# A change to a kernel

A Trainium2 kernel in raw Bass. Each change is traced through the code before it is run; then its result is given, and at the end why.

## The inputs

From the reference program:

~~~python
kernel_name = 'mk_prb_d1_jaxref_r4_c1c510'
~~~

The reference program's inputs, by name, type and shape:

~~~text
L0_attn_x: float32 [4, 512, 512]
L0_attn_ln1_g: float32 [512]
L0_attn_ln1_b: float32 [512]
L0_attn_ln2_g: float32 [512]
L0_attn_ln2_b: float32 [512]
L0_attn_tm_g: float32 [512]
L0_attn_tm_b: float32 [512]
L0_attn_time_decay: float32 [512]
L0_attn_time_first: float32 [512]
L0_attn_Wk: float32 [512, 512]
L0_attn_Wv: float32 [512, 512]
L0_attn_Wr: float32 [512, 512]
L0_attn_Wo: float32 [512, 512]
L0_attn_bo: float32 [512]
L0_attn_cm_g: float32 [512]
L0_attn_cm_b: float32 [512]
L0_attn_Wck: float32 [512, 2048]
L0_attn_Wcv: float32 [2048, 512]
L0_attn_Wcr: float32 [512, 512]
L0_ffn_Wq: float32 [512, 512]
L0_ffn_Wk: float32 [512, 512]
L0_ffn_Wv: float32 [512, 512]
L0_ffn_Wo: float32 [512, 512]
L0_ffn_w_ln1: float32 [512]
L0_ffn_w_ln2: float32 [512]
L0_ffn_Wr: float32 [8, 512]
L0_ffn_Wg: float32 [8, 1024, 512]
L0_ffn_Wu: float32 [8, 1024, 512]
L0_ffn_Wd: float32 [8, 512, 1024]
~~~

## The kernel

This version passes the check below. Parts that the changes do not touch are left out, as marked.

~~~python
from contextlib import ExitStack
import concourse.bass as bass
from concourse import mybir
F32 = mybir.dt.float32
F32R = mybir.dt.float32r
BF16 = mybir.dt.bfloat16
ALU = mybir.AluOpType
ACT = mybir.ActivationFunctionType
AX = mybir.AxisListType
P = 128
B, S, H = 4, 512, 512
TT = S // P
# ... lines 13 to 15 left out
I_CM = 2048
# ... lines 17 to 44 left out
def time_mix_phase(nc, psum, ident, d):
# ... lines 46 to 49 left out
    with ExitStack() as ctx:
        def sb(name, shape, dt=F32):
            return ctx.enter_context(nc.sbuf_tensor("tm_" + name, shape, dt))
        def sem(name):
            signals.append(nc.alloc_semaphore(name="tm_" + name))
            return signals[-1]
# ... lines 56 to 71 left out
        x_in = sb("x_in", [P, TT, H])
        xn = sb("xn", [P, TT, H])
        t1 = sb("t1", [P, TT, H])
        xT = sb("xT", [P, HC, S + 2])
        x_hi = sb("x_hi", [P, HC, S], F32R)
        x_lo = sb("x_lo", [P, HC, S], F32R)
        mix = sb("mix", [P, HC, S])
        m_hi = sb("m_hi", [P, HC, S], F32R)
        m_lo = sb("m_lo", [P, HC, S], F32R)
        x2 = sb("x2", [P, TT, H])
        xc_hi = sb("xc_hi", [P, HC, S], F32R)
        xc_lo = sb("xc_lo", [P, HC, S], F32R)
        vmix = sb("vmix", [P, HC])
        A, C = 0, 1
        stats = sb("stats", [P, 2, TT, 6])
        mv = sb("mv", [P, 2, TT, 2])
        rstd = sb("rstd", [P, 2, TT])
        nmr = sb("nmr", [P, 2, TT])
        var_eps = sb("var_eps", [P, 2, TT])
        spare = sb("spare", [P, 8])
        minus_half = sb("minus_half", [P, TT])
        const_in = sem("const_in")
        w_in = sem("w_in")
        w_hi_ready = sem("w_hi_ready")
        w_lo_ready = sem("w_lo_ready")
        consts_ready = sem("consts_ready")
        steps_ready = sem("steps_ready")
        x_loaded = sem("x_loaded")
        stat = [sem("stat_a"), sem("stat_c")]
        rstd_ready = [sem("rstd_a_ready"), sem("rstd_c_ready")]
        xn_ready = sem("xn_ready")
        norm_ready = [sem("norm_a_ready"), sem("norm_c_ready")]
        x_turned = sem("x_turned")
        xc_turned = sem("xc_turned")
        x_split = sem("x_split")
        x_lo_ready = sem("x_lo_ready")
        mix_step = sem("mix_step")
        m_hi_ready = sem("m_hi_ready")
        m_lo_ready = sem("m_lo_ready")
        v_done = sem("v_done")
        vmix_step = sem("vmix_step")
        r_done = sem("r_done")
        r_ready = sem("r_ready")
        res_loaded = sem("res_loaded")
        x2_step = sem("x2_step")
        xc_hi_ready = sem("xc_hi_ready")
        xc_lo_ready = sem("xc_lo_ready")
        rc_done = sem("rc_done")
# ... lines 120 to 125 stand in the diff
        CONSTS = HC + 2
        R = TT + 1
        tokens = "(j p) h -> p j h"
        block = ctx.enter_context(nc.Block())
        @block.sync
        def _(sp):
            def load_x(b):
                sp.dma_start(x_in[:, :, :], d["x"][b].rearrange(tokens, p=P)).then_inc(x_loaded, 16)
            def xn_rows_out(b):
                sp.wait_ge(xn_ready, b * TT + TT)
                sp.dma_start(d["xn"][b].rearrange(tokens, p=P), xn[:, :, :]).then_inc(xn_out, 16)
            def xc_halves_out(b):
                sp.wait_ge(xc_hi_ready, b * HC + HC)
                sp.dma_start(d["xc_hi"][b], xc_hi[:, :, :].bitcast(F32)).then_inc(xc_out, 16)
                sp.wait_ge(xc_lo_ready, b * HC + HC)
                sp.dma_start(d["xc_lo"][b], xc_lo[:, :, :].bitcast(F32)).then_inc(xc_out, 16)
            def sequence(b, before, more, more2):
                sp.wait_ge(xn_out, b * 16 + 16)
                sp.dma_start(xn_res[:, :, :], d["xn"][b].rearrange(tokens, p=P)).then_inc(res_loaded, 16)
                if more:
# ... lines 146 to 153 stand in the diff
            sp.dma_start(vecs[:, :, :], d["vecs"]).then_inc(const_in, 16)
            for n in range(4):
                sp.dma_start(rows[:, n, :], d["rows"][n:n + 1, :].partition_broadcast(P)).then_inc(const_in, 16)
            sp.dma_start(bo_row[:, :], d["rows"][4:5, :]).then_inc(const_in, 16)
            for n in range(3):
                sp.dma_start(w_stage[:, n, :], d["w_tm"][n]).then_inc(w_in, 16)
            sp.dma_start(wo[:, :, :], d["w_tm"][3].rearrange("p (k n) -> p k n", k=HC)).then_inc(res_loaded, 16)
            xn_rows_out(0)
            load_x(1)
            sp.wait_ge(res_loaded, 16)
            sp.wait_ge(consts_ready, CONSTS)
            sp.wait_ge(w_lo_ready, 3)
            sequence(0, False, True, True)
            with sp.Fori(1, B - 2) as b:
                sequence(b, True, True, True)
            sequence(B - 2, True, True, False)
            sequence(B - 1, True, False, False)
# ... lines 171 to 177 stand in the diff
        def _(pool):
            pool.iota(steps_left[:, :], [[-1, S]], base=S - 1, channel_multiplier=0,
                      allow_small_or_imprecise_dtypes=True).then_inc(steps_ready, 1)
            pool.memset(minus_half[:, :], -0.5).then_inc(steps_ready, 1)
            pool.wait_ge(steps_ready, 2)
            def inverse_root(chain, at):
                pool.wait_ge(stat[chain], at + 2 * TT + 1)
                pool.tensor_tensor(rstd[:, chain, :], var_eps[:, chain, :], minus_half[:, :],
                                   ALU.pow).then_inc(rstd_ready[chain], 1)
            def low(dst, src, hi, hi_ready, first, step, ready):
                for c in range(HC):
                    pool.wait_ge(hi_ready, first + step * (c + 1))
                    pool.tensor_tensor(dst[:, c, :], src(c), hi[:, c, :].bitcast(F32), ALU.subtract).then_inc(ready, 1)
            def low_x(b):
                low(x_lo, lambda c: xT[:, c, 1:S + 1], x_hi, x_split, b * 2 * HC, 2, x_lo_ready)
            def low_mix(b):
# ... lines 194 to 201 stand in the diff
                if before:
                    inverse_root(C, (b - 1) * STATS_C + MOMENTS + AFFINE)
                if more:
                    inverse_root(A, (b + 1) * STATS_A + MOMENTS)
                    inverse_root(A, (b + 1) * STATS_A + 2 * MOMENTS + AFFINE)
                if before:
                    low_xc(b - 1, xcT)
                if more:
                    low_x(b + 1)
                    low_mix(b + 1)
            inverse_root(A, 0)
            inverse_root(A, MOMENTS)
            inverse_root(A, 2 * MOMENTS + AFFINE)
            low_x(0)
            low_mix(0)
            sequence(0, False, True)
# ... lines 218 to 226 stand in the diff
                act.wait_ge(stat[chain], at + MOMENTS)
                for j in range(TT):
                    act.activation(dst[:, j, :], src[:, j, :], ACT.Identity, bias=nmr[:, chain, j:j + 1],
                                   scale=rstd[:, chain, j:j + 1]).then_inc(ready, 1)
            def norm_x(b):
                normed(xn, x_in, A, b * STATS_A, xn_ready)
            def norm_x1(b):
                normed(t1, t1, A, b * STATS_A + 2 * MOMENTS + AFFINE, norm_ready[A])
            def norm_x2(b):
                normed(t2, t2, C, b * STATS_C + MOMENTS + AFFINE, norm_ready[C])
            def split_x(b):
                for c in range(HC):
                    act.wait_ge(x_turned, b * HC + c + 1)
                    act.activation(xT[:, c, 1:S + 1], psum[c][:, :], ACT.Identity, bias=vecs[:, V_TMB, c:c + 1],
                                   scale=vecs[:, V_TMG, c:c + 1]).then_inc(x_split, 1)
                    act.activation(x_hi[:, c, :], psum[c][:, :], ACT.Identity, bias=vecs[:, V_TMB, c:c + 1],
                                   scale=vecs[:, V_TMG, c:c + 1]).then_inc(x_split, 1)
            def split_xc(b, xcT):
                act.wait_ge(xc_out, b * 32 + 32)
                for c in range(HC):
                    act.wait_ge(xc_turned, b * HC + c + 1)
                    act.activation(xcT[:, c, :], psum[HC + c][:, :], ACT.Identity, bias=vecs[:, V_CMB, c:c + 1],
                                   scale=vecs[:, V_CMG, c:c + 1])
                    act.activation(xc_hi[:, c, :], psum[HC + c][:, :], ACT.Identity, bias=vecs[:, V_CMB, c:c + 1],
                                   scale=vecs[:, V_CMG, c:c + 1]).then_inc(xc_hi_ready, 1)
            def high_mix(b):
                for c in range(HC):
                    act.wait_ge(mix_step, b * 2 * HC + 2 * c + 2)
                    act.activation(m_hi[:, c, :], mix[:, c, :], ACT.Copy).then_inc(m_hi_ready, 1)
            def gate_r(b, before):
                if before:
                    act.wait_ge(x2_out, b * 16)
                for j in range(TT):
                    act.wait_ge(r_done, b * R + j + 1)
                    act.activation(x2[:, j, :], psum[HC + j][:, :], ACT.Sigmoid).then_inc(r_ready, 1)
            def gate_rc(b, rc, last=False):
                for j in range(TT):
                    act.wait_ge(rc_done, b * TT + j + 1)
                    act.activation(rc[:, j, :], psum[HC + j][:, :], ACT.Sigmoid).then_inc(rc_ready, 1)
                    if last:
                        act.wait_ge(rc_ready, b * TT + TT + j + 1)
                        act.dma_start(d["rc"][b][j * P:(j + 1) * P, :], rc[:, j, :]).then_inc(rc_out, 16)
                if not last:
                    act.wait_ge(rc_ready, b * TT + 2 * TT)
                    act.dma_start(d["rc"][b].rearrange(tokens, p=P), rc[:, :, :]).then_inc(rc_out, 16)
            def sequence(b, before, more):
                if more:
                    norm_x(b + 1)
                if before:
                    norm_x2(b - 1)
                gate_r(b, before)
                if before:
# ... lines 279 to 283 left out
                if before:
# ... lines 285 to 306 left out
        def _(dve):
# ... lines 308 to 330 left out
            def first_moments_x(b, before):
                dve.wait_ge(x_loaded, b * 16 + 16)
                if before:
                    dve.wait_ge(xn_out, b * 16)
                moments(A, x_in, b * STATS_A, LN_EPS)
            def norm_xn(b):
                at = b * STATS_A + MOMENTS
                dve.wait_ge(xn_ready, b * TT + TT)
                moments(A, xn, at, LN12_EPS)
                scales(A, at, b * 3 + 1)
                affine_norm(A, t1, xn, R_G1, R_B1, at + MOMENTS)
                moments(A, t1, at + MOMENTS + AFFINE, LN12_EPS)
                scales(A, at + MOMENTS + AFFINE, b * 3 + 2)
            def first_moments_x2(b):
                moments(C, x2, b * STATS_C, LN12_EPS)
            def norm_x2(b):
                at = b * STATS_C
                scales(C, at, b * 2)
                affine_norm(C, t2, x2, R_G2, R_B2, at + MOMENTS)
# ... lines 350 to 358 left out
            def time_sums(b, before):
# ... lines 360 to 366 left out
                if before:
# ... lines 368 to 370 left out
            def residual(b):
                dve.wait_ge(r_done, b * R + R)
                for j in range(TT):
                    dve.wait_ge(r_ready, b * TT + j + 1)
                    dve.tensor_tensor(x2[:, j, :], x2[:, j, :], psum[0][:, :], ALU.mult).then_inc(x2_step, 1)
                dve.wait_ge(res_loaded, b * 16 + 32)
                for j in range(TT):
                    dve.wait_ge(x2_step, b * 2 * TT + j + 1)
                    dve.tensor_tensor(x2[:, j, :], x2[:, j, :], xn_res[:, j, :], ALU.add).then_inc(x2_step, 1)
                dve.wait_ge(x2_step, b * 2 * TT + 2 * TT)
            def sequence(b, before, more, more2):
                if more:
                    scales(A, (b + 1) * STATS_A, (b + 1) * 3)
                if before:
                    norm_x2(b - 1)
                time_sums(b, before)
                if before:
# ... lines 388 to 427 left out
        def _(pe):
# ... lines 429 to 466 left out
            def rc(b):
                pe.wait_ge(xc_lo_ready, b * HC + HC)
                by_token(2, xc_hi, xc_lo, rc_done)
            def sequence(b, before, more):
                if before:
# ... lines 472 to 475 left out
                if before:
                    pe.wait_ge(r_ready, b * TT + TT)
                    turn_xc(b - 1)
                if more:
                    pe.wait_ge(x2_step, b * 2 * TT + TT)
                    turn_x(b + 1)
                if before:
                    rc(b - 1)
# ... lines 484 to 496 left out
            rc(B - 1)
    nc.clear_and_free_semaphores(signals)
    nc.all_engine_barrier()
class Router:
    MEMBER, SLOTS, DONE = 1, 38 + E, 50 + E
    MASKS, CONSTS = 5, 10
    def __init__(self, nc, ctx, routing):
        def sb(nm, shape, dt=F32):
            return ctx.enter_context(nc.sbuf_tensor("rt_" + nm, shape, dt))
# ... lines 506 to 513 left out
        self.before = sb("before", [P, P], BF16)
# ... lines 515 to 554 left out
        def sem(nm):
            return ctx.enter_context(self.nc.semaphore("rt_" + nm))
# ... lines 557 to 562 left out
    def masks_on_pool(self, pool):
# ... lines 564 to 570 left out
        pool.affine_select(out=self.before[:, :], in_=self.ones[:, :], compare_op=ALU.is_gt, fill=0.0, base=0,
# ... lines 572 to 580 left out
    def on_pe(self, pe):
# ... lines 582 to 584 left out
        pe.matmul(self.rank_bank[:, 0:T_ALL * E], lhsT=self.before[:, :], rhs=member, start=True,
# ... lines 586 to 705 left out
def heads_phase(nc, psum, ident, causal, routing, first_tile, route, d):
# ... lines 707 to 716 left out
    DEEP = 4
    CHUNKS = I_CM // (DEEP * P)
# ... lines 719 to 726 left out
    PT_COLS = sum(T_COLS)
# ... lines 728 to 737 left out
        middle = 93 * min(max(s - LAG, 0), N - LAG) // (N - LAG)
        late = 2 * max(s - N, 0)
        return early + middle + late
    def step_of(k):
        for s in range(STEPS):
            if k < pieces_before(s + 1):
                return s
        return STEPS
    order, fresh, slices = [], [], []
    def lay_out():
        placed = 0
        for m in range(DEEP):
            slices.append(("up", 0, 0, m))
        for n in range(B * CHUNKS):
            b, c = divmod(n, CHUNKS)
            downs = [("down", b, c, m) for m in range(DEEP)]
            block = []
            for m in range(DEEP):
                block.append(("up", b, c, m))
                here = len(order) + len(block)
                if m < DEEP - 1 and placed < B and step_of(here) >= HEADS * placed + FIRST_PROJ:
                    cut = m + 1
                    for i in range(cut):
                        mine = [("proj", placed, 0, q) for q in range(DEEP) if q * cut // DEEP == i]
                        fresh.append([len(slices) + q for q in range(len(mine))])
                        slices.extend(mine)
                    for i in range(DEEP):
                        block.append(("proj", placed, 0, i))
                        fresh.append([])
                    rest = DEEP - cut
                    for i in range(rest):
                        mine = [downs[q] for q in range(DEEP) if q * rest // DEEP == i]
                        fresh.append([len(slices) + q for q in range(len(mine))])
                        slices.extend(mine)
                    placed += 1
            if len(block) == DEEP:
                for m in range(DEEP):
                    fresh.append([len(slices)])
                    slices.append(downs[m])
            for m in range(DEEP):
                block.append(downs[m])
                if n + 1 < B * CHUNKS:
                    fresh.append([len(slices)])
                    slices.append(("up", *divmod(n + 1, CHUNKS), m))
                else:
                    fresh.append([])
            order.extend(block)
        assert placed == B and len(fresh) == len(order) == B * 2 * DEEP * CHUNKS + B * TT
    lay_out()
# ... lines 787 to 793 stand in the diff
    assert proj_at[B - 1] == pieces_before(STEPS)
    square_at, scale_at, turn_at, logits_at = {}, {}, {}, {}
    choose_at, odds_at, weigh_at = {}, {}, {}
    for b in range(B):
        k0 = proj_at[b]
        slow = 2 if b < B - 1 else 1
        for j in range(TT):
            square_at[k0 + 1 + j] = b, j
            scale_at[k0 + 2 + slow * j] = b, j
            turn_at[k0 + 3 + slow * j] = b, j
            logits_at[k0 + 4 + slow * j] = b, j
        end = k0 + 4 + slow * (TT - 1)
        choose_at[end] = b
        odds_at[end + 1] = b
        weigh_at[end + 2] = b
    count_at = max(weigh_at)
    TAIL = proj_at[B - 1]
    def turn_bank(b, j):
        return psum[7] if b < B - 1 else psum[1 + j % 3]
    def logits_cols(b, j):
        return psum[7][:, 0:E] if b < B - 1 else psum[7][:, j * E:(j + 1) * E]
    with ExitStack() as ctx:
        def sb(name, shape, dt=F32):
            return ctx.enter_context(nc.sbuf_tensor("hd_" + name, shape, dt))
        def sem(name):
            return ctx.enter_context(nc.semaphore("hd_" + name))
        qk = sb("qk", [P, SLOTS, 2, S], F32R)
        q2, k2 = qk[:, :, 0, :], qk[:, :, 1, :]
        v_raw = sb("v_raw", [P, 2, TT, PAIR])
        v_hi = sb("v_hi", [P, V_SLOTS, TT, V_HI_COLS], F32R)
        v_lo = sb("v_lo", [P, V_SLOTS, TT, V_LO_COLS], F32R)
        with ExitStack() as same:
            p_full, o, relu, a = (same.enter_context(nc.sbuf_tensor("hd_" + n, shape, F32)) for n, shape in (
                ("p_full", [P, 2, PT_COLS]), ("o", [P, O_SLOTS, S]), ("relu", [P, DEEP, S]), ("a", [P, DEEP, S])))
        p_lo = sb("p_lo", [P, 2, PT_COLS], F32R)
        o_lo = sb("o_lo", [P, O_SLOTS, S], F32R)
        a_hi = sb("a_hi", [P, DEEP, S], F32R)
        a_lo = sb("a_lo", [P, DEEP, S], F32R)
        p_hi = sb("p_hi", [P, 2, PT_COLS], F32R)
        sums_rec = sb("sums_rec", [PAIR, S])
        max_rows = sb("max_rows", [SET, S], F32R)
        row_max = sb("row_max", [P, TT, 2 * SET])
        masked = sb("masked", [P, 2, S], BF16)
        o_hi = sb("o_hi", [P, O_SLOTS, S], F32R)
        raw = sb("raw", [P, RAW, S])
        up_hi = sb("up_hi", [P, DEEP, HC, P], F32R)
        up_lo = sb("up_lo", [P, DEEP, HC, P], F32R)
        down_hi = sb("down_hi", [P, DEEP, H], F32R)
# ... lines 842 to 863 left out
        odds = sb("odds", [P, TT])
        odds1 = sb("odds1", [P, TT])
        routes = sb("routes", [P, B, ROUTE])
        route.use(ctx, psum[2], psum[3], routes)
        consts_ready = sem("consts_ready")
        const_in = sem("const_in")
        slot_in = [sem(f"slot_in{n}") for n in range(SLOTS)]
        v_in = [sem(f"v_in{n}") for n in range(2)]
        v_hi_ready = sem("v_hi_ready")
        v_lo_ready = sem("v_lo_ready")
        scores_done = sem("scores_done")
        max_step = sem("max_step")
        max_turned = sem("max_turned")
        max_rows_ready = sem("max_rows_ready")
        max_in = sem("max_in")
        turned_done = sem("turned_done")
        exp_ready = sem("exp_ready")
        cut_ready = sem("cut_ready")
        p_hi_ready = sem("p_hi_ready")
        p_lo_ready = sem("p_lo_ready")
        heads_done = sem("heads_done")
        rec_ready = sem("rec_ready")
        o_ready = sem("o_ready")
        o_hi_ready = sem("o_hi_ready")
        o_lo_ready = sem("o_lo_ready")
        raw_in = [sem(f"raw_in{n}") for n in range(RAW)]
        w_hi_ready = sem("w_hi_ready")
        w_lo_ready = sem("w_lo_ready")
        x_zero = sem("x_zero")
        x_in = sem("x_in")
        up_done = sem("up_done")
        relu_ready = sem("relu_ready")
        a_full = sem("a_full")
        a_hi_ready = sem("a_hi_ready")
        a_lo_ready = sem("a_lo_ready")
        sum_done = sem("sum_done")
        sum_taken = sem("sum_taken")
        gate_in = [sem(f"gate_in{n}") for n in range(2)]
        gated = sem("gated")
        xn_in = sem("xn_in")
        sq_ready = sem("sq_ready")
        mean_ready = sem("mean_ready")
        rstd_ready = sem("rstd_ready")
        norm_ready = sem("norm_ready")
        rows_out = [sem(f"rows_out{n}") for n in range(2)]
        rows_turned = sem("rows_turned")
        xT_ready = sem("xT_ready")
        logits_done = sem("logits_done")
# ... lines 912 to 918 stand in the diff
        sent = sem("sent")
        first_in = sem("first_in")
        first_rows = sem("first_rows")
        CONSTS = 6
        S_BANK, T_BANK = psum[0:2], psum[2:4]
        o_bank, misc_bank = psum[4], psum[7]
        def up_bank(k):
            return psum[4] if k >= TAIL and ups_before[k] % 2 else psum[5]
        def sum_bank(k):
            return psum[0] if k >= TAIL and sums_before[k] % 2 else psum[6]
        tokens = "(j p) h -> p j h"
        x_cols = slice(2, S + 2)
        def pieces(s):
            return range(pieces_before(s), pieces_before(s + 1))
        block = ctx.enter_context(nc.Block())
        @block.sync
        def _(sp):
            def load_slice(w):
                kind, b, c, m = slices[w]
                src = {"up": d["w_up"][c * DEEP + m], "down": d["w_dn"][c * DEEP + m],
                       "proj": d["w_o"][m]}[kind]
                sp.dma_start(raw[:, w % RAW, :], src).then_inc(raw_in[w % RAW], 16)
            def load_slot(g):
                b, c, part = feature_rows(g)
                sp.dma_start(qk[0:STACK, g % SLOTS, :, :].bitcast(F32), d["qk"][b, part, :, c]).then_inc(slot_in[g % SLOTS], 16)
            def load_v(p):
                b, half, c = pair_cols(p)
                cols = slice(c * P + half * PAIR, c * P + half * PAIR + PAIR)
                sp.dma_start(v_raw[:, p % 2, :, :], d["v"][b][:, :, cols]).then_inc(v_in[p % 2], 16)
            def load_mix(b):
                sp.dma_start(x_hi[:, :, x_cols].bitcast(F32), d["xc_hi"][b]).then_inc(x_in, 16)
                sp.dma_start(x_lo[:, :, x_cols].bitcast(F32), d["xc_lo"][b]).then_inc(x_in, 16)
            def load_xn(b):
                sp.dma_start(xp[:, :, :], d["xn"][b].rearrange(tokens, p=P)).then_inc(xn_in, 16)
            def load_gate(b, j):
                n = b * TT + j
                sp.dma_start(gate[:, n % 2, :], d["rc"][b, j * P:(j + 1) * P, :]).then_inc(gate_in[n % 2], 16)
            load_slice(0)
            load_slot(0)
            load_slice(1)
            load_mix(0)
            load_slice(2)
            load_slice(3)
            load_slot(1)
            load_slice(4)
            load_slice(5)
            for w in range(DEEP):
                sp.wait_ge(w_lo_ready, w + 1)
                load_slice(w + RAW)
                load_slot(w + 2)
            sp.dma_start(vecs[:, :, :], d["vecs"]).then_inc(const_in, 16)
            sp.dma_start(wr[:, :, :], d["w_r"]).then_inc(const_in, 16)
            for g in range(DEEP + 2, SLOTS):
                load_slot(g)
            load_v(0)
            load_v(1)
# ... lines 975 to 983 stand in the diff
                        sp.wait_ge(w_lo_ready, w + 1)
                        load_slice(w + RAW)
                kind, b, c, m = order[k]
                if kind == "up" and c == CHUNKS - 1 and m == DEEP - 1 and b + 1 < B:
                    sp.wait_ge(up_done, ups_before[k] + 1)
                    load_mix(b + 1)
                if kind == "down" and c == CHUNKS - 1 and b * TT + m + 2 < B * TT:
                    sp.wait_ge(gated, b * TT + m + 1)
                    load_gate(*divmod(b * TT + m + 2, TT))
            for s in range(STEPS):
                for k in pieces(s):
                    follow(k)
                if SLOTS <= s + 3 < N:
                    sp.wait_ge(turned_done, 3 * (s + 3 - SLOTS) + 3)
                    load_slot(s + 3)
                if s % 2 == 0 and 2 <= s // 2 - 1 < N // 2:
                    sp.wait_ge(v_lo_ready, s // 2 - 2)
                    load_v(s // 2 - 1)
                if s % HEADS == 0 and 2 * HEADS <= s:
                    b = s // HEADS - 1
                    sp.wait_ge(norm_ready, b * TT)
                    sp.wait_ge(added, 16 * adds_before[proj_at[b - 1] + TT])
                    load_xn(b)
            for k in range(TAIL, PIECES):
                follow(k)
                if k == proj_at[B - 1] + TT:
                    sp.wait_ge(turned_done, 3 * N)
                    sp.dma_start(first_tile[2][:, :, :], d["vecs"]).then_inc(first_in, 16)
            sp.wait_ge(sent, B * 32 * TT)
            sp.dma_start(routing[0][:, :, :], d["table"].rearrange("(p s) w -> p s w", p=P)).then_inc(table_in, 16)
            sp.wait_ge(route.step, route.DONE)
            e = sp.value_load(routing[1][0:1, 0:1], min_val=0, max_val=E - 1)
# ... lines 1016 to 1022 stand in the diff
        def _(pool):
            pool.memset(v_hi[:, :, :, :].bitcast(F32), 0.0).then_inc(consts_ready, 1)
            pool.memset(v_lo[:, :, :, :].bitcast(F32), 0.0).then_inc(consts_ready, 1)
            pool.wait_ge(consts_ready, 2)
            for place in range(2):
                at = 2 * HD + place * V_HI_STEP
                pool.memset(v_hi[:, :, :, at:at + HD].bitcast(F32), 1.0).then_inc(consts_ready, 1)
            pool.iota(prefer[:, :], [[-1, E]], base=E, channel_multiplier=0,
# ... lines 1031 to 1042 stand in the diff
                pool.wait_ge(exp_ready, 3 * i + part + 1)
                at = (0, S, 2 * S)[part]
                blocks = len(T_PARTS[part])
                pool.affine_select(out=p_full[:, i % 2, at:at + blocks * P], in_=p_full[:, i % 2, at:at + blocks * P],
                                   compare_op=ALU.is_ge, fill=0.0, base=0, pattern=[[0, blocks], [1, P]],
                                   channel_multiplier=-1).then_inc(cut_ready, 1)
            def inverse_root(k):
                if k in square_at:
                    b, j = square_at[k]
                    pool.wait_ge(mean_ready, b * TT + j + 1)
                    pool.tensor_tensor(rstd[:, j:j + 1], mean_sq[:, j:j + 1], minus_half[:, :], ALU.pow).then_inc(rstd_ready, 1)
            def add(k):
                kind, b, c, j = order[k]
                if kind == "proj":
                    pool.wait_ge(sum_taken, sums_before[k] + 1)
                    add_rows(k, b, j, xp)
                if kind == "down" and c == CHUNKS - 1:
                    pool.wait_ge(gated, b * TT + j + 1)
                    add_rows(k, b, j, acc)
            late = []
            for s in range(STEPS):
                i = s - LAG
                ks = pieces(s)
                if 0 <= i < N:
                    cut(i, 0)
                    cut(i, 1)
                for k in ks[:1]:
                    inverse_root(k)
                if 0 <= i < N:
                    cut(i, 2)
                for k in late + list(ks[:1]):
                    add(k)
                for k in ks[1:]:
                    inverse_root(k)
                late = list(ks[1:])
            for k in late:
                add(k)
            for k in range(TAIL, PIECES):
                inverse_root(k)
                add(k)
                if k == proj_at[B - 1]:
                    pool.wait_ge(turned_done, 3 * N)
                    pool.wait_ge(scores_done, 3 * N)
                    route.masks_on_pool(pool)
                    route.pairs_on_pool(pool)
                    pool.dma_start(d["table"].rearrange("(p s) w -> p s w", p=P),
                                   route.fill[:, :, :]).then_inc(table_filled, 16)
                if k == count_at + 2:
                    pool.wait_ge(table_filled, 16)
                    pool.wait_ge(route.step, route.SLOTS)
                    for b in range(B):
                        for t in range(TT):
                            for n in range(2):
                                pool.indirect_dma_start(
                                    out=d["table"],
                                    out_offset=bass.IndirectOffsetOnAxis(ap=route.places[:, n, b, t:t + 1], axis=0),
                                    in_=route.pair[:, n, b, t, :], in_offset=None).then_inc(sent, 16)
            pool.wait_ge(table_in, 16)
            for j in range(TP):
                pool.indirect_dma_start(
                    out=first_tile[0][:, j, :], out_offset=None, in_=d["rows_in"].rearrange("b s h -> (b s) h"),
                    in_offset=bass.IndirectOffsetOnAxis(ap=routing[0][:, j, 0:1], axis=0),
                    bounds_check=TOKENS - 1, oob_is_err=False).then_inc(first_rows, 16)
            pool.wait_ge(added, 16 * adds_before[PIECES])
        @block.scalar
        def _(act):
            def weight(w):
                kind, b, c, m = slices[w]
                act.wait_ge(raw_in[w % RAW], w // RAW * 16 + 16)
                if kind == "up":
                    n = (b * CHUNKS + c) * DEEP + m - DEEP
# ... lines 1114 to 1116 left out
                else:
                    k = order.index((kind, b, c, 0))
# ... lines 1119 to 1122 left out
            def begin(k):
                kind, b, c, m = order[k]
# ... lines 1125 to 1141 left out
            def finish(k):
                kind, b, c, m = order[k]
# ... lines 1144 to 1154 left out
                if k in scale_at:
# ... lines 1156 to 1164 left out
                    act.dma_start(d["rows_in"][b, j * P:(j + 1) * P, :], rows[:, j % 2, :]).then_inc(rows_out[n % 2], 16)
# ... lines 1166 to 1243 left out
        def _(dve):
# ... lines 1245 to 1252 left out
            def begin(k):
                kind, b, c, m = order[k]
# ... lines 1255 to 1262 left out
                if kind == "down" and c == 0:
                    if b:
                        dve.wait_ge(added, 16 * adds_before[order.index(("down", b - 1, CHUNKS - 1, m)) + 1])
                    dve.tensor_copy(acc[:, m, :], sum_bank(k)[:, :]).then_inc(sum_taken, 1)
                elif kind == "down":
                    before = sums_before[order.index(("down", b, c - 1, m))]
                    dve.wait_ge(sum_taken, before + 1)
                    dve.tensor_tensor(acc[:, m, :], sum_bank(k)[:, :], acc[:, m, :], ALU.add).then_inc(sum_taken, 1)
                    if c == CHUNKS - 1:
# ... lines 1272 to 1275 left out
                elif kind == "proj":
# ... lines 1277 to 1289 left out
            def finish(k):
                kind, b, c, m = order[k]
# ... lines 1292 to 1412 left out
        def _(pe):
# ... lines 1414 to 1489 left out
            def down(k, b, c, j):
                def ready(q):
                    pe.wait_ge(w_lo_ready, slice_at["down", b, c, q] + 1)
                    pe.wait_ge(a_lo_ready, ups_before[k] - DEEP + q + 1)
                total(k, lambda q: a_hi[:, q, :], lambda q: a_lo[:, q, :], j, ready)
            def project(k, b, j):
                def ready(q):
                    pe.wait_ge(w_lo_ready, slice_at["proj", b, 0, q] + 1)
# ... lines 1498 to 1523 left out
            def piece(k):
                kind, b, c, m = order[k]
                if kind == "up":
                    up(k, b, c, m)
                elif kind == "down":
                    down(k, b, c, m)
# ... lines 1530 to 1566 left out
def experts_phase(nc, psum, ident, routing, first_tile, d):
# ... lines 1568 to 1581 left out
    with ExitStack() as ctx:
        def sb(nm, shape, dt=F32):
            return ctx.enter_context(nc.sbuf_tensor("ex_" + nm, shape, dt))
        def sem(nm):
            return ctx.enter_context(nc.semaphore("ex_" + nm))
# ... lines 1587 to 1631 left out
        rows_in = d["rows_in"].rearrange("b s h -> (b s) h")
# ... lines 1633 to 1656 left out
        def _(sp):
            def tile(n):
                e = sp.value_load(experts[0:1, bass.ds(n, 1)], min_val=0, max_val=E - 1)
# ... lines 1660 to 1670 left out
        def _(pool):
# ... lines 1672 to 1676 left out
            def fetch(pos, turn, count):
                at = slice(SUB_AT[pos], SUB_AT[pos] + JS[pos])
                pool.tensor_copy(fetch_at[:, at, :],
                                 table[:, bass.ds(turn * TURN_SUBS + SUB_AT[pos], JS[pos]), :]).then_inc(fetch_at_ready, 1)
                pool.wait_ge(fetch_at_ready, count)
                pool.tensor_tensor(idle[:, 1:2], idle[:, 0:1], idle[:, 0:1], ALU.add)
                for j in range(JS[pos]):
                    pool.indirect_dma_start(
                        out=x_in[pos][:, j, :], out_offset=None, in_=rows_in,
                        in_offset=bass.IndirectOffsetOnAxis(ap=fetch_at[:, SUB_AT[pos] + j, 0:1], axis=0),
                        bounds_check=TOKENS - 1, oob_is_err=False).then_inc(x_loaded[pos], 16)
            def add_rows(chunk):
# ... lines 1689 to 1693 left out
                for j in range(JS[pos]):
                    s = SUB_AT[pos] + j
                    pool.indirect_dma_start(
                        out=d["out"], out_offset=bass.IndirectOffsetOnAxis(ap=add_at[:, s, 0:1], axis=0),
                        in_=y[:, s, :], in_offset=None, compute_op=ALU.add).then_inc(y_out, 16)
            def take_places(chunk):
                pos = chunk.pos
                at = slice(SUB_AT[pos], SUB_AT[pos] + JS[pos])
                pool.tensor_copy(add_at[:, at, :],
                                 table[:, bass.ds(chunk.turn * TURN_SUBS + SUB_AT[pos], JS[pos]), :]).then_inc(add_at_ready, 1)
# ... lines 1704 to 1901 left out
        def _(pe):
# ... lines 1903 to 1956 left out
            def down(chunk):
# ... lines 1958 to 1973 left out
            def step(chunk, more):
# ... lines 1975 to 1978 left out
                down(chunk)
# ... lines 1980 to 1994 left out
def project_phase(nc, psum, ident, d):
    N_W = 3
    with ExitStack() as ctx:
        def sb(name, shape, dt=F32):
            return ctx.enter_context(nc.sbuf_tensor("pj_" + name, shape, dt))
        def sem(name):
            return ctx.enter_context(nc.semaphore("pj_" + name))
# ... lines 2002 to 2005 left out
        xn = sb("xn", [P, TT, H])
# ... lines 2007 to 2041 left out
        tokens = "(j p) h -> p j h"
        block = ctx.enter_context(nc.Block())
        @block.sync
        def _(sp):
            def load_x(b):
                sp.dma_start(xn[:, :, :], d["xn"][b].rearrange(tokens, p=P)).then_inc(xn_loaded, 16)
# ... lines 2048 to 2080 left out
        def _(act):
            def squares(b):
                act.wait_ge(xn_loaded, b * 16 + 16)
                for j in range(TT):
                    act.activation(junk[:, j, :], xn[:, j, :], ACT.Square, accum_out=sq[:, j:j + 1]).then_inc(sq_ready, 1)
            def scaled(b):
                act.wait_ge(rstd_ready, b + 1)
                for j in range(TT):
                    act.activation(xn[:, j, :], xn[:, j, :], ACT.Copy, scale=rstd[:, j:j + 1]).then_inc(norm_ready, 1)
# ... lines 2090 to 2164 left out
        def _(pe):
            def turn(b):
                pe.wait_ge(norm_ready, b * TT + TT)
                for c in range(HC):
                    if b:
                        pe.wait_ge(q_lo_ready, (b - 1) * HC + c + 1)
                    for j in range(TT):
                        i = pe.transpose(psum[HC + c][:, j * P:(j + 1) * P], xn[:, j, c * P:(c + 1) * P], ident)
                    i.then_inc(x_turned, 1)
            def by_feature(n, b, bank, done):
                for m in range(HC):
                    if n == 1 and b:
                        pe.wait_ge(v_ready, (b - 1) * TT + m + 1)
                    for k in range(HC):
                        cols = slice(m * P, (m + 1) * P)
                        last = mm3(pe, psum[bank + m][:, :], w_hi[:, n, k, cols], w_lo[:, n, k, cols],
                                   x_hi[:, b % 2, k, :], x_lo[:, b % 2, k, :], k == 0, k == HC - 1)
                    last.then_inc(done, 1)
            def by_token(b):
                for j in range(TT):
                    pe.wait_ge(k_lo_ready, b * HC + j + 1)
                    for k in range(HC):
                        cols = slice(j * P, (j + 1) * P)
                        last = mm3(pe, psum[j][:, :], x_hi[:, b % 2, k, cols], x_lo[:, b % 2, k, cols],
                                   w_hi[:, 2, k, :], w_lo[:, 2, k, :], k == 0, k == HC - 1)
                    last.then_inc(v_done, 1)
            turn(0)
            for b in range(B):
                if b == 0:
                    pe.wait_ge(w_lo_ready, 1)
                pe.wait_ge(x_lo_ready, b * HC + HC)
                by_feature(0, b, HC, q_done)
                if b == 0:
                    pe.wait_ge(w_lo_ready, 2)
                by_feature(1, b, 0, k_done)
                if b + 1 < B:
                    turn(b + 1)
                if b == 0:
                    pe.wait_ge(w_lo_ready, 3)
                by_token(b)
def constants(nc, ident, causal, d):
    with ExitStack() as ctx:
        filled = ctx.enter_context(nc.semaphore("c_filled"))
        block = ctx.enter_context(nc.Block())
        @block.gpsimd
        def _(pool):
            pool.memset(ident[:, :], 0.0).then_inc(filled, 1)
            pool.memset(causal[:, :], 0.0).then_inc(filled, 1)
            pool.wait_ge(filled, 2)
            pool.affine_select(out=ident[:, :], in_=ident[:, :], compare_op=ALU.not_equal, fill=1.0, base=0,
                               pattern=[[-1, P]], channel_multiplier=1).then_inc(filled, 1)
            pool.affine_select(out=causal[:, S - P:S], in_=causal[:, S - P:S], compare_op=ALU.is_ge, fill=NEG, base=0,
# ... lines 2217 to 2223 stand in the diff
    d["table"] = nc.dram_tensor("scratch_table", [P * SUBS, 2], I32, kind="Internal").ap()
    with ExitStack() as ctx:
        psum = [ctx.enter_context(nc.psum_tensor(f"bank{n}", [P, 512], F32)) for n in range(8)]
        ident = ctx.enter_context(nc.sbuf_tensor("ident", [P, P], F32))
        causal = ctx.enter_context(nc.sbuf_tensor("causal", [P, S], BF16))
        routing = (ctx.enter_context(nc.sbuf_tensor("table", [P, SUBS, 2], I32)),
                   ctx.enter_context(nc.sbuf_tensor("experts", [P, TILES], I32)))
        def first_tensors(scope, name):
            return (scope.enter_context(nc.sbuf_tensor(name + "_x", [P, TP, H], F32)),
                    scope.enter_context(nc.sbuf_tensor(name + "_w", [P, 2 * HC * CH + CK * H], F32)),
                    scope.enter_context(nc.sbuf_tensor(name + "_gain", [P, 8, HC], F32)))
        with ExitStack() as lent:
            first_tile = first_tensors(lent, "first")
            route = Router(nc, lent, routing)
        constants(nc, ident, causal, d)
        time_mix_phase(nc, psum, ident[:, :], d)
        project_phase(nc, psum, ident[:, :], d)
        heads_phase(nc, psum, ident[:, :], causal[:, :], routing, first_tile, route, d)
        first_tensors(ctx, "kept")
        experts_phase(nc, psum, ident[:, :], routing, first_tile, d)
def kernel(**inputs):
    import numpy as np
    import concourse.bacc as bacc
    from concourse.bass_utils import run_bass_kernel_spmd
    g = {n.replace("L0_", ""): np.asarray(a) for n, a in inputs.items()}
    def in_tiles(w):
        k = w.shape[0] // P
        return w.reshape(k, P, -1).transpose(1, 0, 2).reshape(P, -1)
    def up_chunks(w):
        return w.reshape(HC, P, -1, CH).transpose(2, 1, 0, 3).reshape(-1, P, HC * CH)
    def down_chunks(w):
        return w.reshape(-1, CK, P, H).transpose(0, 2, 1, 3).reshape(-1, P, CK * H)
    def per_feature(v):
        return v.reshape(HC, P).T
    def experts_up(w):
        return np.concatenate([up_chunks(w[e].T) for e in range(E)])
    arrays = {
        "x": g["attn_x"],
        "w_tm": np.stack([in_tiles(g["attn_" + n]) for n in ("Wv", "Wr", "Wcr", "Wo")]),
        "w_at": np.stack([in_tiles(g["ffn_" + n].T) for n in ("Wq", "Wk", "Wv")]),
        "w_r": g["ffn_Wr"].T.reshape(HC, P, E).transpose(1, 0, 2),
        "w_o": g["ffn_Wo"].T.reshape(HC, P, H),
        "w_up": g["attn_Wck"].reshape(HC, P, -1, P).transpose(2, 1, 0, 3).reshape(-1, P, HC * P),
        "w_dn": g["attn_Wcv"].reshape(-1, P, H),
        "w_moe": np.concatenate([experts_up(g["ffn_Wg"]), experts_up(g["ffn_Wu"]),
                                 np.concatenate([down_chunks(g["ffn_Wd"][e].T) for e in range(E)])], axis=2),
        "vecs": np.stack([per_feature(g[n]) for n in (
            "attn_tm_g", "attn_tm_b", "attn_time_first", "attn_time_decay", "attn_cm_g", "attn_cm_b",
# ... lines 2272 to 2276 left out
    d = {n[3:]: nc.dram_tensor(n, a.shape, F32, kind="ExternalInput").ap() for n, a in arrays.items()}
# ... lines 2278 to 2281 left out
~~~

## The check

Each version is built for the chip and then run in the instruction-level simulator with its race detector on. The run must end, and the outputs must be finite and agree with the reference within bounds. A version can fail by a data race, a semaphore race, a deadlock, NaN or inf, wrong values, a read of memory that it has not written, or a refusal by the build. The simulator fills memory that was never written with NaN and refuses most reads of bytes that still belong to an earlier tile. The race detector takes semaphore waits and drains, with what follows from them, as order. Queue order serves between TensorE's matmuls and transposes, except in the row-tile case below; on another engine it does not order a compute instruction's write after an earlier compute instruction's read, whatever the distance. It also counts as data races, when nothing orders them, two engines on one PSUM bank and 32-partition quadrant, reads included; two matmuls from different row tiles of one tiling mode into one bank and quadrant; and two Pool instructions in which different Q7 cores both read or both write the same 16 partitions, the cores being counted from each operand's start partition. A wait on an engine's compute instruction covers its earlier compute instructions. Most reads of SBUF or PSUM bytes last written under another tensor's name are refused, padding included.

## Change 1, to the kernel above

~~~diff
--- before.py
+++ after.py
@@ -120,6 +120,7 @@
         rc_ready = sem("rc_ready")
         xn_out = sem("xn_out")
         x2_out = sem("x2_out")
+        x_copied = sem("x_copied")
         xc_out = sem("xc_out")
         rc_out = sem("rc_out")
         N_CONST = 6
@@ -146,8 +147,8 @@
                     xn_rows_out(b + 1)
                 if more2:
                     load_x(b + 2)
-                sp.wait_ge(x2_step, b * 2 * TT + 2 * TT)
-                sp.dma_start(d["x2"][b].rearrange(tokens, p=P), x2[:, :, :]).then_inc(x2_out, 16)
+                sp.dma_start(d["out"][bass.ds(b * S, S), :].rearrange("(p r) h -> p (r h)", p=P),
+                             d["x"][b].rearrange("(p r) h -> p (r h)", p=P)).then_inc(x_copied, 16)
                 if before:
                     xc_halves_out(b - 1)
             load_x(0)
@@ -171,7 +172,7 @@
             xc_halves_out(B - 1)
             sp.wait_ge(w_in, 16 * 3)
             sp.wait_ge(xn_out, 16 * B)
-            sp.wait_ge(x2_out, 16 * B)
+            sp.wait_ge(x_copied, 16 * B)
             sp.wait_ge(xc_out, 32 * (B + 1))
             sp.wait_ge(rc_out, 16 * (B + TT))
         @block.gpsimd
@@ -194,8 +195,14 @@
                 low(m_lo, lambda c: mix[:, c, :], m_hi, m_hi_ready, b * HC, 1, m_lo_ready)
             def low_xc(b, xcT):
                 low(xc_lo, lambda c: xcT[:, c, :], xc_hi, xc_hi_ready, b * HC, 1, xc_lo_ready)
+            def add_x2(b):
+                pool.wait_ge(x_copied, b * 16 + 16)
+                pool.wait_ge(x2_step, b * 2 * TT + 2 * TT)
+                pool.dma_start(d["out"][bass.ds(b * S, S), :].rearrange(tokens, p=P), x2[:, :, :], accum_op=ALU.add,
+                               max_dma_last_dim=4 * H).then_inc(x2_out, 16)
             def sequence(b, before, more):
                 if before:
+                    add_x2(b - 1)
                     inverse_root(C, (b - 1) * STATS_C)
                 if more:
                     inverse_root(A, (b + 1) * STATS_A)
@@ -218,9 +225,11 @@
             with pool.Fori(1, B - 1) as b:
                 sequence(b, True, True)
             sequence(B - 1, True, False)
+            add_x2(B - 1)
             inverse_root(C, (B - 1) * STATS_C)
             inverse_root(C, (B - 1) * STATS_C + MOMENTS + AFFINE)
             low_xc(B - 1, mix)
+            pool.wait_ge(x2_out, 16 * B)
         @block.scalar
         def _(act):
             def normed(dst, src, chain, at, ready):
@@ -787,7 +796,7 @@
     PIECES = len(order)
     ups_before = [sum(o[0] == "up" for o in order[:k]) for k in range(PIECES + 1)]
     sums_before = [k - ups_before[k] for k in range(PIECES + 1)]
-    adds_before = [B + sum(o[0] == "proj" or o[0] == "down" and o[2] == CHUNKS - 1 for o in order[:k])
+    adds_before = [sum(o[0] == "proj" or o[0] == "down" and o[2] == CHUNKS - 1 for o in order[:k])
                    for k in range(PIECES + 1)]
     slice_at = {w: n for n, w in enumerate(slices)}
     proj_at = [order.index(("proj", b, 0, 0)) for b in range(B)]
@@ -912,7 +921,6 @@
         logits_taken = sem("logits_taken")
         routed = sem("routed")
         odds_ready = sem("odds_ready")
-        x_out = sem("x_out")
         added = sem("added")
         table_filled = sem("table_filled")
         table_in = sem("table_in")
@@ -975,9 +983,6 @@
             load_xn(0)
             for j in range(2):
                 load_gate(0, j)
-            for b in range(B):
-                sp.dma_start(d["out"][b * S:(b + 1) * S, :].rearrange("(p r) h -> p (r h)", p=P),
-                             d["x"][b].rearrange("(p r) h -> p (r h)", p=P)).then_inc(x_out, 16)
             def follow(k):
                 for w in fresh[k]:
                     if w + RAW < len(slices):
@@ -1016,7 +1021,6 @@
             sp.dma_start(first_tile[1][:, :], d["w_moe"][e * CHUNKS_E]).then_inc(first_in, 16)
             sp.wait_ge(first_in, 16 * 2)
             sp.wait_ge(first_rows, 16 * TP)
-            sp.wait_ge(x_out, 16 * B)
             for n in range(2):
                 sp.wait_ge(rows_out[n], 16 * B * TT // 2)
         @block.gpsimd
@@ -1031,12 +1035,9 @@
                       allow_small_or_imprecise_dtypes=True).then_inc(consts_ready, 1)
             pool.memset(minus_half[:, :], -0.5).then_inc(consts_ready, 1)
             pool.wait_ge(consts_ready, CONSTS)
-            pool.wait_ge(x_out, 16 * B)
-            for b in range(B):
-                pool.dma_start(d["out"][b * S:(b + 1) * S, :].rearrange("(p r) h -> p (r h)", p=P),
-                               d["x2"][b].rearrange("(p r) h -> p r h", p=P), accum_op=ALU.add, max_dma_last_dim=4 * H).then_inc(added, 16)
             def add_rows(k, b, j, src):
-                pool.wait_ge(added, 16 * adds_before[k])
+                if adds_before[k]:
+                    pool.wait_ge(added, 16 * adds_before[k])
                 at = b * S + j * P
                 pool.dma_start(d["out"][at:at + P, :], src[:, j, :], accum_op=ALU.add, max_dma_last_dim=4 * H).then_inc(added, 16)
             def cut(i, part):
@@ -2217,7 +2218,7 @@
                                pattern=[[-1, P]], channel_multiplier=1).then_inc(filled, 1)
             pool.wait_ge(filled, 4)
 def build(nc, d):
-    for name, shape in (("xn", [B, S, H]), ("x2", [B, S, H]), ("rc", [B, S, H]), ("rows_in", [B, S, H]),
+    for name, shape in (("xn", [B, S, H]), ("rc", [B, S, H]), ("rows_in", [B, S, H]),
                         ("xc_hi", [B, P, HC, S]), ("xc_lo", [B, P, HC, S]),
                         ("qk", [B, HC, 3 * HD, HC, 2, S]), ("v", [B, P, TT, H])):
         d[name] = nc.dram_tensor("scratch_" + name, shape, F32, kind="Internal").ap()
~~~

### Trace

1. The hunks, in order.
   - Time mix: a new semaphore `x_copied`.
   - SP `sequence`: the wait `x2_step >= b*2*TT + 2*TT` and the store of `x2` to `d["x2"]` go. A DRAM to DRAM copy of `d["x"][b]` into `d["out"]` replaces them and increments `x_copied`.
   - SP tail: the wait on `x2_out` becomes a wait on `x_copied`.
   - Pool: `add_x2(b)` waits for `x_copied` and `x2_step`, then does an accumulating DMA of `x2` into `d["out"]`, with `x2_out`. It is called as `add_x2(b - 1)` at the head of `sequence`, and for B-1 after it.
   - Pool tail: a wait on `x2_out`.
   - Heads: `adds_before` loses its B; `x_out`, the copies, the four x2 adds and their waits go; `add_rows` skips its wait at zero.
   - Build: `scratch_x2` goes.

2. Is the accumulating DMA legal where it is issued? It is on `pool`; the Trainium skill's DMA page ties accumulation during DMA to the GpSimd path. Source and destination are both F32, and with `rearrange(tokens, p=P)` on the destination both sides are [128, 4, 512]. Each element of `out` is named once. This closes by the issuing engine and the shapes.

3. Are bytes of `out` accumulated before the copy has landed? The lines `pool.wait_ge(x_copied, b * 16 + 16)` and `pool.wait_ge(x2_step, b * 2 * TT + 2 * TT)` stand before the add. For b = 0 the values are 16 and 8. With one copy in flight, 16 means it has landed. Whether a second copy can be in flight is taken up in step 8.

4. Is `x2` overwritten while the add reads it? `gate_r(b, before)` does `act.wait_ge(x2_out, b * 16)`; for b = 1 that is 16, the full count of `add_x2(0)`. The add is issued at the head of Pool's `sequence(1)` without needing `gate_r(1)`, so there is no cycle. The last read is covered by `pool.wait_ge(x2_out, 16 * B)`.

5. Heads: with `adds_before[k] == 0`, the first `add_rows` follows the end of the time mix, whose Pool tail waits `x2_out` 64 before the barrier. Later adds wait 16 times the number of earlier adds. The totals agree with the four removed adds having been counted as B, and SP's `load_xn` and DVE's `acc` waits use the same array. The values close.

6. The removed wait in SP's `sequence` needs its own list. It guarded the `x2` store, but SP also ran on from it into the next `sequence`, which begins

   `sp.wait_ge(xn_out, b * 16 + 16)`
   `sp.dma_start(xn_res[:, :, :], d["xn"][b]...).then_inc(res_loaded, 16)`

   `xn_res` is one buffer, [:, :, :] every time. Its reader is DVE's `residual(b)`: `dve.tensor_tensor(x2[:, j, :], x2[:, j, :], xn_res[:, j, :], ALU.add).then_inc(x2_step, 1)`. The fifth to eighth `x2_step` increments of a batch are exactly these reads, and the removed wait was for 8 per batch. Does another line keep load b+1 behind residual(b)?

7. By hand for SP, b = 0:
   - `sequence(0)`: wait `xn_out` 16, issue load 0 of `xn_res` (`res_loaded` 16 to 32).
   - `more`: `xn_rows_out(1)` waits `xn_ready` 8 and stores xn; `load_x(2)`; then the new copy, with no wait.
   - `before` is False, so there is no `xc_halves_out`.
   - `sequence(1)`: wait `xn_out` 32, then load 1 into the same `xn_res`.

   What does `xn_ready` 8 depend on? It is ACT's `norm_x(1)`, first in ACT's `sequence(0)`, before `gate_r(0, ...)`. It needs `stat[A]` at STATS_A + MOMENTS, from DVE's `scales(A, (b + 1) * STATS_A, ...)`, which is the first line of DVE's `sequence(0)`. Pool's `sequence(0)` supplies the root at `inverse_root(A, (b + 1) * STATS_A)`. `residual(0)` needs `r_done` 5 and `r_ready` from `gate_r(0)`, which ACT issues after `norm_x(1)`. So none of the printed waits leading to load 1 follows `residual(0)`. `xn_out` 32 adds only the completion of the xn store.

   Does SP wait for load 0 itself? Its only wait on `res_loaded` is for 16, the `wo` load, before `sequence(0)`. So load 1 writes `xn_res` with nothing ordering it after load 0's write or after the DVE reads of load 0's data. Two DMAs of one queue are not ordered, as the Trainium skill's page on DMA states. The count `res_loaded >= 32` in `residual(0)` can also be filled in part by load 1. The finding is an unordered write to `xn_res`, present on every schedule.

8. The remaining question on `x_copied`: can copy b+1 be in flight before Pool passes its wait for copy b? For the middle trips copy b+1 follows `xn_ready` of b+2, which needs Pool's `inverse_root(A, ...)` for b+2, issued after `add_x2(b)` in the same Pool `sequence`. For the last trip `more` is False: between copy 2 and copy 3 SP waits only on `xc_hi_ready` and `xc_lo_ready` for batch 1 and on `xn_out` 64. None of these follows Pool's wait for 48, so copy 3 could help meet it. That is a second fault of the semaphore kind, reached much later.

9. Weighing: the removal of the `x2_step` wait on SP leaves `xn_res` unguarded between batches 0 and 1. Load 1 against load 0, and against the reads of `residual(0)`, is a data race certain by the ordering and met at the start of `sequence(1)`. The shared `res_loaded` count arises from the same cause and could be named instead; wrong values would follow if the run went on. The `x_copied` doubt at the last batch comes after. The forecast is a data race on `xn_res`.

Verdict before the run: it fails with a data race (chance of passing: 4 in 100).

### Result

The version failed with a data race.

~~~text
RaceCondition: Single-core race (core 0)
READ(tm_xn_res) without proper synchronization with prior op WRITE(tm_xn_res) that updates tm_res_loaded to 48, but this READ only waited on tm_res_loaded >= 32. The prior op is SDMA packets on HWDGE queue of SP (qSPDynamicHW) engines 0,1,2,3,4,5,6,7,8,9,10,11,12,13,14,15 (#17 on engine 0).
Prior Instruction I-106 :  SP DMACopy wait:S[tm_xn_out]>=32 out=[dt.float32@tm_xn_res_set:[[2048, 128], [512, 4], [1, 512]]] in=[dt.float32@scratch_xn_set+262144:[[512, 128], [65536, 4], [1, 512]]] queue=qSPDynamicHW mode=Copy oob_is_err=True cce_op=AluOpType.bypass single_packet=False ant_dge_precooked=True  update:S[tm_res_loaded]+=16
Current Instruction I-805 : DVE TensorTensor wait:S[tm_x2_step]>=1 out=[dt.float32@tm_x2_set:[[2048, 128], [1, 512]]] in=[dt.float32@tm_x2_set:[[2048, 128], [1, 512]], dt.float32@tm_xn_res_set:[[2048, 128], [1, 512]]] op=AluOpType.add  update:S[tm_x2_step]++1
~~~

## Trying a fix

Steps 6 and 7 found this fault. I-106 is SP's load 1, raising `tm_res_loaded` to 48; I-805 is the add in `residual(0)`, which waited for 32. Step 8's `x_copied` fault needs cure too. Restoring the removed `x2_step` wait before the copy serves both.

~~~diff
--- before.py
+++ after.py
@@ -148,4 +148,5 @@
                 if more2:
                     load_x(b + 2)
+                sp.wait_ge(x2_step, b * 2 * TT + 2 * TT)
                 sp.dma_start(d["out"][bass.ds(b * S, S), :].rearrange("(p r) h -> p (r h)", p=P),
                              d["x"][b].rearrange("(p r) h -> p (r h)", p=P)).then_inc(x_copied, 16)
~~~

Load b+1 now follows all reads in `residual(b)`. Copy b+1 follows `residual(b+1)`, hence `gate_r(b+1)`, its `x2_out` wait and the end of `add_x2(b)`, so it cannot fill that add's `x_copied` count. No cycle appears: `residual(b)` needs only add b-1, whose copy is earlier. A hidden fault in the new accumulating DMA or in left-out heads lines remains the risk, though passing is likely. Chance of passing: 88 in 100.

The patched version passed the check.

The pass confirms that the restored wait cures the race on `xn_res`; the patched version was not run on a chip. That the `x_copied` fault was real was never shown by a run, and no run tested its cure alone. Printed waits support it: copy 3 now follows `gate_r(3)`, whose `x2_out` wait for 48 follows `add_x2(2)`. Given up is the overlap of copy b with `residual(b)`.

## Why change 1 failed

The deciding rule comes from the code and the message: a wait for one count does not order a read with the write behind a later increment of that semaphore. Before the change, the wait for 8 `x2_step` per batch protected these lines, since the last four of those increments are the reads of `xn_res`.

A chip would be open to harm too: nothing holds load 1 until the read is done, so batch 1's rows could be added to batch 0 (not run).

The trace in hindsight. The forecast was right, and steps 6 and 7 decided it. One part of steps 7 and 9 is false: that load 1 is unordered after load 0, and that load 1 could help fill `res_loaded >= 32`. The xn store counted by `xn_out >= 32` was issued after load 0 on the same queue, both over 128 partitions, and the Trainium skill's page on DMA states that a semaphore increment lands only after every earlier write of its engine. Load 0 has therefore landed before load 1 is issued. The message agrees: load 1 was not reported against load 0, only the later DVE read against load 1.

Step 7 rests in part on left-out lines, since where `first_moments_x` is called is not printed; the message settles that load 1 can run before the read.

Step 8's second fault, copy 3 able to help meet Pool's wait for 48, follows from the printed lines but was not run to, the race coming first.

To carry over. When a semaphore wait is removed, with or without the instruction it guarded, list every later DMA of that engine that the wait also held back, and check that each buffer they refill is still ordered after its last reader.
